# A change to a kernel

A Trainium2 kernel in raw Bass. Each change is traced through the code before it is run; then its result is given, and at the end why.

## The inputs

From the reference program:

~~~python
kernel_name = 'mk_prb_d4_jaxref_r8_775e81'
~~~

The reference program's inputs, by name, type and shape:

~~~text
L0_attn_inputs: float32 [16, 256, 128]
L0_attn_W_in: float32 [128, 512]
L0_attn_K_conv: float32 [4, 1, 256]
L0_attn_b_conv: float32 [256]
L0_attn_W_x: float32 [128, 96]
L0_attn_W_dt: float32 [64, 256]
L0_attn_b_dt: float32 [256]
L0_attn_A_log: float32 [256, 16]
L0_attn_D: float32 [256]
L0_attn_W_out: float32 [256, 128]
L0_attn_b_out: float32 [128]
L0_ffn_norm_weight: float32 [128]
L0_ffn_router_weight: float32 [16, 128]
L0_ffn_router_bias: float32 [16]
L0_ffn_fc1_weight: float32 [12, 512, 128]
L0_ffn_fc1_bias: float32 [12, 512]
L0_ffn_fc2_weight: float32 [12, 128, 512]
L0_ffn_fc2_bias: float32 [12, 128]
L0_ffn_constant_vectors: float32 [2, 128]
L1_attn_Wq: float32 [128, 128]
L1_attn_bq: float32 [128]
L1_attn_Wk: float32 [128, 128]
L1_attn_bk: float32 [128]
L1_attn_Wv: float32 [128, 128]
L1_attn_bv: float32 [128]
L1_attn_Wo: float32 [128, 128]
L1_attn_bo: float32 [128]
L1_ffn_w1: float32 [8, 352, 128]
L1_ffn_w2: float32 [8, 128, 352]
L1_ffn_w3: float32 [8, 352, 128]
L1_ffn_new_w1: float32 [1, 352, 128]
L1_ffn_new_w2: float32 [1, 128, 352]
L1_ffn_new_w3: float32 [1, 352, 128]
L1_ffn_gate_weight: float32 [8, 128]
L1_ffn_new_gate_weight: float32 [1, 128]
L1_ffn_gate_bias: float32 [1]
L2_attn_w_qkv: float32 [128, 384]
L2_attn_b_qkv: float32 [384]
L2_attn_a_q: float32 [8, 16]
L2_attn_b_q: float32 [16, 8]
L2_attn_a_v: float32 [8, 16]
L2_attn_b_v: float32 [16, 8]
L2_attn_w_proj: float32 [128, 128]
L2_attn_b_proj: float32 [128]
L2_ffn_ln_g: float32 [128]
L2_ffn_ln_b: float32 [128]
L2_ffn_attn_w: float32 [128, 128]
L2_ffn_attn_b: float32 [128]
L2_ffn_gate_w: float32 [128, 8]
L2_ffn_w1: float32 [8, 128, 512]
L2_ffn_b1: float32 [8, 512]
L2_ffn_w2: float32 [8, 512, 128]
L2_ffn_b2: float32 [8, 128]
L2_ffn_next_w: float32 [128, 128]
L2_ffn_next_b: float32 [128]
L3_attn_ln_g: float32 [128]
L3_attn_ln_b: float32 [128]
L3_attn_W_in: float32 [128, 640]
L3_attn_b_in: float32 [640]
L3_attn_W_out: float32 [256, 128]
L3_attn_b_out: float32 [128]
L3_attn_gamma_q: float32 [128]
L3_attn_beta_q: float32 [128]
L3_attn_gamma_k: float32 [128]
L3_attn_beta_k: float32 [128]
L3_ffn_wg: float32 [128, 8]
L3_ffn_w1: float32 [8, 128, 512]
L3_ffn_b1: float32 [8, 512]
L3_ffn_w2: float32 [8, 512, 128]
L3_ffn_b2: float32 [8, 128]
~~~

## The kernel

This version passes the check below. Parts that the changes do not touch are left out, as marked.

~~~python
from collections import namedtuple
from contextlib import ExitStack, contextmanager
import concourse.bass as bass
from concourse import mybir
F32 = mybir.dt.float32
BF16 = mybir.dt.bfloat16
I32 = mybir.dt.int32
ALU = mybir.AluOpType
ACT = mybir.ActivationFunctionType
AX_X = mybir.AxisListType.X
P = 128
D = 128
# ... lines 13 to 23 left out
DI, DS, DTR, TAPS = 256, 16, 64, 4
DC = DI // P
# ... lines 26 to 300 left out
def mamba_front(nc, g, t, u, gate_d, delta, bc_d, r, disp, ybuf, scattered, f):
# ... lines 302 to 308 left out
    with section(nc, "front", *ROUTE, "xz_ready", "gate_ready", "gate_out0", "gate_out1", "act_done", "biased",
                 "b_out_in", "near_in", "delta_in", "dt_ready", "dtx_done", "z_ready", "zb_done", "bc_done",
                 "bc_out0", "bc_out1", "abs_done", "exp_done", "ln_done", "delta_done", "neg_a") as s:
        gate = s.sb("gate", [P, 2, DC, T])
# ... lines 313 to 316 left out
        b_dt = s.sb("b_dt", [P, DC])
# ... lines 318 to 323 left out
        e = s.sb("e", [P, DC, N])
# ... lines 325 to 335 left out
        with nc.Block() as block:
# ... lines 337 to 373 left out
            def _(pe):
# ... lines 375 to 386 left out
                def steps(ch):
# ... lines 388 to 392 left out
                    for c in range(DC):
# ... lines 394 to 396 left out
                for b in range(BATCH):
# ... lines 398 to 406 left out
                    for c in range(DC):
# ... lines 408 to 412 left out
                    for c in range(DC):
# ... lines 414 to 424 left out
            def _(act):
# ... lines 426 to 437 left out
                for b in range(BATCH):
# ... lines 439 to 447 left out
                    for c in range(DC):
                        ins = nc.scalar.activation(u[:, c, b * T:(b + 1) * T], g.ps[:, 2 * p, c * T:(c + 1) * T],
                                                   ACT.Silu, bias=f.bc[:, c:c + 1])
                    ins.then_inc(s.act_done, 1)
                nc.scalar.preload_act_table_set("natural_log_exp_and_others")
                exponent(0)
                exponent(1)
                logarithm(0)
                absolute(BESIDE)
                exponent(2)
                logarithm(1)
                absolute(BESIDE + 1)
                for ch in range(3, NCH):
                    exponent(ch)
                    logarithm(ch - 1)
                    if ch == BESIDE:
                        absolute(BESIDE + 2)
                act.wait_ge(f.scan_in, 48)
                nc.scalar.activation(f.a_neg[:], f.a_neg[:], ACT.Exp).then_inc(s.neg_a, 1)
                logarithm(NCH - 1)
            @block.vector
            def _(dve):
                def take(ch):
                    dve.wait_ge(s.dt_ready, ch + 1)
                    if ch >= 2:
                        dve.wait_ge(s.z_ready, ch - 1)
                        dve.wait_ge(bc_out[ch % 2], ch // 2 * 16)
                    nc.vector.tensor_copy(dtx[:, ch % 2], g.ps[:, dt_bank(ch), :]).then_inc(s.dtx_done, 1)
                    nc.vector.tensor_copy(bc[:, ch % 2], g.ps[0:W, bc_bank(ch), :]).then_inc(s.bc_done, 1)
                def give(ch):
                    dve.wait_ge(s.z_ready, ch + 1)
                    for c in range(DC):
                        ins = nc.vector.tensor_scalar(delta[:, c, cols(ch)], g.ps[:, z_bank(ch) + c, :], b_dt[:, c:c + 1],
                                                      None, ALU.add)
                    ins.then_inc(s.zb_done, 1)
                def finish(ch):
                    dve.wait_ge(s.ln_done, ch + 1)
                    d = delta[:, :, cols(ch)]
                    nc.vector.scalar_tensor_tensor(out=d, in0=d, scalar=0.0, in1=e[:, :, cols(ch)],
                                                   op0=ALU.max, op1=ALU.add).then_inc(s.delta_done, 1)
                job.vector(dve)
                dve.wait_ge(s.b_out_in, 16)
                nc.vector.tensor_tensor(g.x[:], g.x[:], b_out[:, None, :].to_broadcast([P, NT, D]),
                                        ALU.add).then_inc(s.biased, 1)
                dve.wait_ge(s.delta_in, 64)
                take(0)
                for ch in range(1, BESIDE):
                    give(ch - 1)
                    take(ch)
                give(BESIDE - 1)
                take(BESIDE)
                take(BESIDE + 1)
                give(BESIDE)
                give(BESIDE + 1)
                take(BESIDE + 2)
                finish(0)
                finish(1)
                give(BESIDE + 2)
                for ch in range(2, NCH - 1):
                    finish(ch)
                dve.wait_ge(s.neg_a, 1)
                nc.vector.tensor_scalar(f.a_neg[:], f.a_neg[:], -1.0, None, ALU.mult).then_inc(s.neg_a, 1)
                finish(NCH - 1)
def mamba_scan(nc, g, t, u, gate_d, delta, bc_d, disp, ybuf, r, scattered, f):
    TT = 2 * T
    NB = N // TT
    NQ = NB * DS
    NU = NQ * DC
    DA, E0_BANK, BO, E1_BANK = 0, 4, 5, 7
    Y_BANK = (3, 6)
    PIECES = TT // P
    RING, HELD = 3, 4
    NE, CT = E0 - FIRST_MLP0, CAP0 // P
    W2, B1, B2, WN = FC * P, 2 * FC * P, 2 * FC * P + FC, 2 * FC * P + FC + D
    FIRST, SPACING = NT - SCATTERED_IN_FRONT + 3, 6
    TURN, UP0, UP1, DOWN0, DOWN1 = 0, 2, 4, 6, 7
    A_TURN, A_UP0, A_UP1 = 2, 4, 6
    GRP, SLOTS = 4, 4
    NGRP = NT // GRP
    Q_GATHER = FIRST + SPACING * (NE - 1) + 11
# ... lines 528 to 534 stand in the diff
        d_diag = s.sb("d_diag", [P, DC, P])
        exp_centre = s.sb("exp_centre", [P, 1])
        du = s.sb("du", [P, 2, DC, TT])
        b_rows = s.sb("b_rows", [P, HELD, TT])
        c_rows = s.sb("c_rows", [P, HELD, TT])
        hc = s.sb("hc", [P, RING, TT])
        yg = s.sb("yg", [P, DC, TT])
        gate = s.sb("gate", [P, DC, TT])
        ew = s.sb("ew", [P, 2, WN])
        exin = s.sb("exin", [P, 2, CT, D])
        ext = s.sb("ext", [P, CAP0])
        eht = s.sb("eht", [P, FC, CAP0])
        eyo = s.sb("eyo", [P, CT, D])
        free = g.xn_t[:].rearrange("p (k t) -> p k t", t=TT)
        bu, h = free[:, 0:HELD], free[:, HELD:HELD + 3]
        gb = g.xn[:].rearrange("p (j k i) d -> p j k i d", j=SLOTS, k=2)
        gathered = s.sems[:NGRP]
        weighted, weighted_bank = (s.weighted0, s.weighted1), (E0_BANK, E1_BANK)
        ew_in, ex_in = (s.ew_in0, s.ew_in1), (s.ex_in0, s.ex_in1)
        b_in, c_in = (s.b_in0, s.b_in1, s.b_in2, s.b_in3), (s.c_in0, s.c_in1, s.c_in2, s.c_in3)
        def span(b):
# ... lines 556 to 561 stand in the diff
        def due(q):
            if q < Q_GATHER:
                return 0
            return min(2 * NT, -(-(q - Q_GATHER + 1) * 2 * NT // (Q_LAST - 4 - Q_GATHER)))
        def combined_at(q):
            return range(due(q - 3) // (2 * GRP), due(q - 2) // (2 * GRP)) if 0 <= q < NQ else range(0)
        last_groups = range(due(NQ - 3) // (2 * GRP), NGRP)
        with nc.Block() as block:
            @block.sync
            def _(sp):
                def load_gate(b):
                    if b >= 1:
                        sp.wait_ge(s.yg_ready, b * DC)
                    sp.dma_start(gate[:], gate_d[:, :, span(b)]).then_inc(s.gate_in, 16)
                def load_b(q):
                    if q >= NQ:
                        return
                    b, n = divmod(q, DS)
                    if q >= HELD:
                        sp.wait_ge(s.bu_made, (q - HELD + 1) * DC)
                    sp.dma_start(b_rows[:, q % HELD], bc_d[:, n, span(b)].to_broadcast([P, TT])).then_inc(b_in[q % HELD], 16)
                def load_c(q):
                    if q >= NQ:
# ... lines 585 to 591 stand in the diff
                    if e >= 2:
                        sp.wait_ge(s.y_ready, e - 1)
                    sp.dma_start(ew[:, e % 2], t["f0_packed"][e]).then_inc(ew_in[e % 2], 16)
                def load_tokens(e):
                    if e >= 2:
                        sp.wait_ge(s.turned, e - 1)
                    sp.dma_start(exin[:, e % 2], disp[e * CAP0:(e + 1) * CAP0, :].rearrange("(t p) d -> p t d", p=P)
                                 ).then_inc(ex_in[e % 2], 16)
                def store_result(e):
                    sp.wait_ge(s.y_out, e + 1)
                    sp.dma_start(ybuf[e * CAP0:(e + 1) * CAP0, :].rearrange("(t p) d -> p t d", p=P),
                                 eyo[:]).then_inc(s.stored, 16)
                for q in range(HELD):
                    load_b(q)
                    load_c(q)
                load_gate(0)
                load_weights(0)
                load_weights(1)
                for q in range(NQ):
                    b, n = divmod(q, DS)
                    load_b(q + HELD)
                    load_c(q + HELD)
                    if q == FIRST - 2:
                        sp.wait_ge(scattered, 2 * NT * 16)
                        load_tokens(0)
                        load_tokens(1)
                    e = phase(q, TURN + 1)
                    if e is not None and e + 2 < NE:
                        load_tokens(e + 2)
                    e = phase(q, DOWN1 + 2)
                    if e is not None:
                        store_result(e)
                        if e + 2 < NE:
                            load_weights(e + 2)
                    if b >= 1 and n == 2:
                        load_gate(b)
            @block.gpsimd
            def _(pool):
                nc.gpsimd.memset(exp_centre[:], EXP_CENTRE).then_inc(s.zeroed, 1)
# ... lines 631 to 636 stand in the diff
                    if n == 0:
                        pool.wait_ge(s.stored, NE * 16)
                    if n % (2 * GRP) == 0 and j >= SLOTS:
                        for choice in range(2):
                            pool.wait_ge(weighted[choice], j - SLOTS + 1)
                    pool.indirect_dma_start(gb[:, j % SLOTS, k, i % GRP, :], None, ybuf,
                                            bass.IndirectOffsetOnAxis(ap=r.rows_i[:, k, i:i + 1], axis=0),
                                            bounds_check=ybuf.shape[0] - 1, oob_is_err=False).then_inc(gathered[j], 16)
                for c in range(DC):
                    inputs(0, c)
                for q in range(NQ):
                    b, n = divmod(q, DS)
                    if n == 0:
                        pool.wait_ge(s.du_ready, (b + 1) * DC)
                    pool.wait_ge(b_in[q % HELD], (q // HELD + 1) * 16)
                    for c in range(DC):
                        i = q * DC + c
                        if i >= HELD:
# ... lines 655 to 660 stand in the diff
                        i = SCATTERED_IN_FRONT + q
                        scatter(nc, pool, scattered, g.xn, disp, r, 2, range(i, i + 1))
                    for n in range(due(q - 1), due(q)):
                        fetch(n)
            @block.tensor
            def _(pe):
                def skip_term(b, c):
                    if b >= 1:
                        pe.wait_ge(s.yg_ready, (b - 1) * DC + c + 1)
                    if b == 0 and c == 0:
                        pe.wait_ge(s.skip_made, DC)
# ... lines 672 to 678 stand in the diff
                    if k == 0:
                        pe.wait_ge(s.yg_ready, (b + 1) * DC)
                        if b >= 1:
                            pe.wait_ge(s.o_taken, b)
                        if b == NB - 1:
                            pe.wait_ge(s.combined, 2 * NGRP)
                    out = g.ps[:, BO, k * D:(k + 1) * D]
                    for c in range(DC):
                        nc.tensor.matmul(out, yg[:, c, k * P:(k + 1) * P], w_out[:, c, :], start=(c == 0), stop=False)
                    nc.tensor.matmul(out, g.ident[:], g.x[:, b * PIECES + k, :], start=False,
                                     stop=True).then_inc(s.o_ready, 1)
                def expert(q, part):
                    for half, offset in ((0, DOWN0), (1, DOWN1)):
                        e = phase(q, offset)
                        if e is None:
                            continue
                        pe.wait_ge(s.act_done, (e + 1) * FC)
                        i = 2 * half + part
                        out = g.ps[:, E1_BANK, i * D:(i + 1) * D]
                        for f in range(FC):
                            ins = nc.tensor.matmul(out, eht[:, f, i * P:(i + 1) * P],
                                                   ew[:, e % 2, W2 + f * P:W2 + (f + 1) * P], start=(f == 0),
                                                   stop=(f == FC - 1))
                        if i == CT - 1:
                            ins.then_inc(s.y_ready, 1)
                    for half, offset in ((0, UP0), (1, UP1)):
                        e = phase(q, offset)
                        if e is None:
                            continue
                        if half == 0 and part == 0:
                            pe.wait_ge(ew_in[e % 2], (e // 2 + 1) * 16)
                            pe.wait_ge(s.xt_ready, e + 1)
                        if half == 0 and part == 1 and e >= 1:
                            pe.wait_ge(s.y_out, e)
                        if half == 1:
                            pe.wait_ge(s.act_done, e * FC + part + 1)
                        f = 2 * half + part
                        nc.tensor.matmul(g.ps[:, (E0_BANK, E1_BANK)[part], :], ew[:, e % 2, f * P:(f + 1) * P], ext[:],
                                         start=True, stop=True).then_inc(s.h_ready, 1)
                    e = phase(q, TURN)
                    if e is not None and part == 1:
                        pe.wait_ge(ex_in[e % 2], (e // 2 + 1) * 16)
                        if e >= 1:
                            pe.wait_ge(s.act_done, e * FC)
                        for i in range(CT):
                            ins = nc.tensor.transpose(g.ps[:, E0_BANK, i * P:(i + 1) * P], exin[:, e % 2, i, :],
                                                      g.ident[:])
                        ins.then_inc(s.turned, 1)
                for q in range(NQ):
                    b, n = divmod(q, DS)
                    if n == 1:
                        skip_term(b, 1)
                    if q >= 1:
                        sum_states(2 * q - 1)
                    expert(q, 0)
                    if n == 0:
                        skip_term(b, 0)
                    sum_states(2 * q)
                    if b >= 1 and 2 <= n < 2 + PIECES:
                        project(b - 1, n - 2)
                    expert(q, 1)
                sum_states(NU - 1)
                for k in range(PIECES):
                    project(NB - 1, k)
            @block.scalar
            def _(act):
                act.wait_ge(s.zeroed, 2)
                def decay(i):
                    q, c = divmod(i, DC)
                    b, n = divmod(q, DS)
                    if i >= RING:
                        act.wait_ge(s.scan_done, i - RING + 1)
                    nc.scalar.activation(inner(g.ps[:, DA + i % RING, :]), inner(delta[:, c, span(b)]), ACT.Exp,
                                         scale=a_neg[:, c, n:n + 1], bias=exp_centre[:]).then_inc(s.da_ready, 1)
                def take_out(b):
                    act.wait_ge(s.o_ready, (b + 1) * PIECES)
                    nc.scalar.copy(rows(g.x[:, b * PIECES:(b + 1) * PIECES, :]), g.ps[:, BO, :]).then_inc(s.o_taken, 1)
                def expert(q):
                    e = phase(q, A_TURN)
                    if e is not None:
                        act.wait_ge(s.turned, e + 1)
                        if e >= 1:
                            act.wait_ge(s.h_ready, e * FC)
                        nc.scalar.copy(ext[:], g.ps[:, E0_BANK, :]).then_inc(s.xt_ready, 1)
                    for half, offset in ((0, A_UP0), (1, A_UP1)):
                        e = phase(q, offset)
                        if e is None:
                            continue
                        for f, at in ((2 * half, E0_BANK), (2 * half + 1, E1_BANK)):
                            act.wait_ge(s.h_ready, e * FC + f + 1)
                            if e >= 1 and f == 0:
                                act.wait_ge(s.y_ready, e)
                            nc.scalar.activation(eht[:, f, :], g.ps[:, at, :], ACT.Gelu,
                                                 bias=ew[:, e % 2, B1 + f:B1 + f + 1]).then_inc(s.act_done, 1)
                def weigh(j, k):
                    act.wait_ge(gathered[j], 2 * GRP * 16)
                    if j == 0:
                        act.wait_ge(s.y_out, NE)
                    else:
                        act.wait_ge(s.combined, 2 * (j - 1) + k + 1)
                    for i in range(GRP):
                        ins = nc.scalar.activation(g.ps[:, weighted_bank[k], i * D:(i + 1) * D],
                                                   gb[:, j % SLOTS, k, i, :], ACT.Copy,
                                                   scale=r.w[:, k, j * GRP + i:j * GRP + i + 1])
                    ins.then_inc(weighted[k], 1)
                def skip_scale(c):
                    nc.scalar.activation(d_diag[:, c, :], g.ident[:], ACT.Copy,
                                         scale=d_col[:, c:c + 1]).then_inc(s.skip_made, 1)
                for q in range(NQ):
                    b, n = divmod(q, DS)
                    decay(2 * q)
                    if q == 0:
                        for c in range(DC):
                            skip_scale(c)
                    for j in combined_at(q - 1):
                        weigh(j, 1)
                    decay(2 * q + 1)
                    if b >= 1 and n == 2 + PIECES:
                        take_out(b - 1)
                    expert(q)
                    for j in combined_at(q):
                        weigh(j, 0)
                for j in combined_at(NQ - 1):
                    weigh(j, 1)
                for j in last_groups:
                    for k in range(2):
                        weigh(j, k)
                take_out(NB - 1)
            @block.vector
            def _(dve):
                v = nc.vector
                v.memset(g.ps[:, DA:DA + RING, :].rearrange("p k (n t) -> p (k n) t", t=T)[:, :, 0:1], 0.0
                         ).then_inc(s.zeroed, 1)
                def unit(i):
# ... lines 813 to 822 stand in the diff
                    v.tensor_tensor(hc[:, i % RING], h[:, i % 3], c_rows[:, q % HELD], ALU.mult).then_inc(s.hc_ready, 1)
                def gated(b, c):
                    dve.wait_ge(s.sum_done, ((b + 1) * DS - 1) * DC + c + 1)
                    if c == 0:
                        dve.wait_ge(s.gate_in, (b + 1) * 16)
                        if b >= 1:
                            dve.wait_ge(s.o_ready, b * PIECES)
                    v.tensor_tensor(yg[:, c], g.ps[:, Y_BANK[c], :], gate[:, c], ALU.mult).then_inc(s.yg_ready, 1)
                def take_result(e):
                    dve.wait_ge(s.y_ready, e + 1)
                    if e >= 1:
                        dve.wait_ge(s.stored, e * 16)
                    v.tensor_tensor(eyo[:], g.ps[:, E1_BANK, :].rearrange("p (t d) -> p t d", d=D),
                                    ew[:, e % 2, None, B2:B2 + D].to_broadcast([P, CT, D]), ALU.add).then_inc(s.y_out, 1)
                def combine(j, k):
                    dve.wait_ge(weighted[k], j + 1)
                    n = 2 * j + k
                    if n:
                        dve.wait_ge(s.combined, n)
                    dve.wait_ge(s.o_taken, min((j + 1) * GRP // PIECES, NB - 1))
                    xs = rows(g.x[:, j * GRP:(j + 1) * GRP, :])
                    v.tensor_tensor(xs, g.ps[:, weighted_bank[k], :], xs, ALU.add).then_inc(s.combined, 1)
                for q in range(NQ):
                    b, n = divmod(q, DS)
                    unit(2 * q)
                    if b >= 1 and n == 0:
                        gated(b - 1, 0)
                    e = phase(q, DOWN1 + 1)
                    if e is not None:
                        take_result(e)
                    for j in combined_at(q - 1):
                        combine(j, 0)
                    unit(2 * q + 1)
                    if b >= 1 and n == 0:
                        gated(b - 1, 1)
                    for j in combined_at(q - 1):
                        combine(j, 1)
                for j in combined_at(NQ - 1):
                    for k in range(2):
                        combine(j, k)
                for j in last_groups:
                    for k in range(2):
                        combine(j, k)
                for c in range(DC):
                    gated(NB - 1, c)
SCATTERED_IN_FRONT = 28
def scatter(nc, pool, done, src, disp, r, top, tiles=range(NT)):
    for i in tiles:
        for k in range(top):
            pool.indirect_dma_start(disp, bass.IndirectOffsetOnAxis(ap=r.scat_i[:, k, i:i + 1], axis=0),
                                    src[:, i, :], None, bounds_check=disp.shape[0] - 1,
                                    oob_is_err=False).then_inc(done, 16)
ROUTE = ("r_in", "r_iota", "r_step", "r_shift", "r_exp", "r_chosen", "r_pos", "r_placed", "r_done")
def routing(nc, g, s, sb, t, title, n_exp, top, cap, first, r, banks=(1, 2), scale=None):
    E, K = n_exp, top
    LB, (POS, TOT) = 7, banks
    biased = title in ("route0", "route1")
    bias = r.bias if title == "route0" else sb("bias", [P, E])
    rev = sb("rev", [P, E])
    lg = sb("lg", [P, NT, E])
    p = sb("p", [P, NT, E])
    tmp = sb("tmp", [P, NT, E])
    oh = sb("onehot", [P, K, NT, E])
    chosen = sb("chosen", [P, NT, E], BF16)
    mx = sb("mx", [P, NT])
    val = sb("val", [P, K, NT])
    rm = sb("rm", [P, K, NT])
    sm = sb("sm", [P, NT])
    tot = sb("tot", [P, E, NT])
    inc = sb("inc", [P, E, NT])
    cont = sb("cont", [P, E, NT])
    pos = sb("pos", [P, NT, E])
    slot = sb("slot", [P, K, NT])
    keep = sb("keep", [P, K, NT])
    scat = sb("scat", [P, K, NT])
    cnt = sb("cnt", [P, E])
    cnt_i = sb("cnt_i", [P, E], I32)
    n_tiles = sb("n_tiles", [P, E])
    ends = sb("ends", [P, E])
    ones_e = sb("ones_e", [P, E])
# ... lines 903 to 1257 left out
def gated_and_experts(nc, g, t, out, disp, ybuf, r):
# ... lines 1259 to 1265 left out
    HELD = 3
# ... lines 1267 to 1271 left out
    with section(nc, "gau", *ROUTE, *names, "w_in", "xs_ready", "turned", "xt_ready",
                 "z_ready", "u_ready", "v_ready", "z_done", "u_done", "v_done", "vb_done", "scaled", "qk_ready",
                 "s_ready", "relu_done", "a_ready", "o_ready", "g_ready", "f_ready", "f_taken", "x_step", "biased", "marked", "cleared", "scattered",
# ... lines 1275 to 1311 left out
        exin = s.sb("exin", [P, HELD, CT, ROW])
# ... lines 1313 to 1325 left out
        with nc.Block() as block:
            @block.sync
            def _(sp):
# ... lines 1329 to 1331 left out
                def load_tokens(e):
                    if e >= HELD:
                        for p in range(2):
                            sp.wait_ge(stored[p], landed(p, e - HELD + 1))
                    sp.dma_start(exin[:, e % HELD], disp[e * CAP3:(e + 1) * CAP3, :].rearrange("(t p) d -> p t d", p=P)
                                 ).then_inc(ex_in[e % HELD], 16)
                sp.wait_ge(s.scattered, NT * 16)
                for e in range(HELD):
                    load_tokens(e)
                for e in range(E3):
                    if e + 2 < E3:
                        load_weights(e + 2)
                    if e + HELD < E3:
                        load_tokens(e + HELD)
# ... lines 1346 to 1359 left out
            def _(pool):
# ... lines 1361 to 1372 left out
                for c in range(NC):
                    lo, n = CUTS[c % 2]
                    pool.wait_ge(s.y_out, c + 1)
                    for i in range(n):
                        place = exin[:, c // 2 % HELD, lo + i, ID:ID + 1].bitcast(I32)
# ... lines 1378 to 1380 left out
            def _(pe):
# ... lines 1382 to 1425 left out
                def values(b):
# ... lines 1427 to 1435 left out
                    ins.then_inc(s.o_ready, 1)
# ... lines 1437 to 1443 left out
                def turn_tokens(c):
# ... lines 1445 to 1448 left out
                    pe.wait_ge(ex_in[e % HELD], (e // HELD + 1) * 16)
# ... lines 1450 to 1453 left out
                    for i in range(n):
                        ins = nc.tensor.transpose(g.ps[:, TY_BANK, i * P:(i + 1) * P], exin[:, e % HELD, lo + i, 0:D],
# ... lines 1456 to 1509 left out
            def _(act):
# ... lines 1511 to 1542 left out
                def silu_v(b):
# ... lines 1544 to 1546 left out
                    if b >= 2:
                        act.wait_ge(s.o_ready, b - 1)
# ... lines 1549 to 1585 left out
            def _(dve):
# ... lines 1587 to 1590 left out
                def attend(b):
# ... lines 1592 to 1594 left out
                    if b >= 1:
                        dve.wait_ge(s.o_ready, b)
# ... lines 1597 to 1618 left out
                def gated(b):
                    dve.wait_ge(s.o_ready, b + 1)
# ... lines 1621 to 1770 left out
def attention(nc, g, title, prologue, project, wv, bv, wo, bo, q_parts, k_parts, causal, scale, moe=None, disp=None,
# ... lines 1772 to 1776 left out
    RING = 4
# ... lines 1778 to 1797 left out
    with section(nc, title, *names, *PROJECT, "w_in", "filled", "ones_set", "consts", "biased", "qk_in0", "qk_in1", "qk_in2", "qk_in3",
                 "mx_in0", "mx_in1", "m_ready", "m_taken", "m_step", "nm_ready", "turned_nm", "mt_ready",
                 "s_ready", "p_ready", "pv_done", "o_taken", "ot_turned", "r_step", "n_done", "back_turned",
# ... lines 1801 to 1867 left out
        pr = s.sb("pr", [P, RING, 2, W])
# ... lines 1869 to 1888 left out
        def last_sums():
            return range(sum(len(due_sums(step)) for step in steps), 2 * NT) if moe else []
# ... lines 1891 to 1900 left out
        with nc.Block() as block:
# ... lines 1902 to 1954 left out
            def _(pe):
# ... lines 1956 to 2007 left out
                def values(gi, k):
                    b, jg = divmod(gi, NG)
                    if k == 0:
                        if jg == 0:
                            pe.wait_ge(s.vx_ready, b + 1)
                        if gi >= 1:
                            pe.wait_ge(s.o_taken, gi)
                        pe.wait_ge(s.p_ready, 2 * gi + 2)
                    q0 = k * P if causal else 0
                    for r in range(4):
                        i, half = 2 * gi + r // 2, r % 2
                        ins = nc.tensor.matmul(g.ps[r * 32:(r + 1) * 32, O_BANK, q0:T],
                                               vx[:, b % 2, k, 4 * jg + r, :],
                                               pr[:, i % RING, half, k * T:k * T + T - q0],
# ... lines 2022 to 2024 left out
                def turn_outputs(b, q):
                    pe.wait_ge(s.o_taken, (b + 1) * NG)
# ... lines 2027 to 2066 left out
                for step in steps:
                    b, j = divmod(step, PAIRS)
                    if (moe or dense) and step == MID:
                        pe.wait_ge(s.m_taken, MID + LEAD)
                        pe.wait_ge(s.p_ready, MID)
                        pe.wait_ge(s.o_taken, MID // 2 - 1)
# ... lines 2073 to 2091 left out
            def _(act):
# ... lines 2093 to 2096 left out
                def exponent(i):
                    act.wait_ge(s.s_ready, i + 1)
                    if i >= RING:
                        act.wait_ge(s.pv_done, i // 2 - 1)
                    at = 2 * s_slot(i)
                    nc.scalar.activation(pr[:, i % RING], g.ps[:, at:at + 2, 0:W], ACT.Exp,
                                         scale=scale).then_inc(s.p_ready, 1)
                def take_outputs(gi):
                    act.wait_ge(s.pv_done, gi + 1)
                    nc.scalar.copy(ot[:, gi // NG % 2, gi % NG, :], g.ps[:, O_BANK, 0:T]).then_inc(s.o_taken, 1)
# ... lines 2107 to 2462 left out
def layer0(nc, g, t, x_in):
    with ExitStack() as l:
# ... lines 2465 to 2467 left out
        gate_d = nc.dram_tensor("gate0", (P, DC, N), F32, kind="Internal").ap()
        bc_d = nc.dram_tensor("states0", (1, 2 * DS, N), F32, kind="Internal").ap()
        m = l.enter_context(section(nc, "moe0", "scattered", "taps_in", "taps_scaled", "scan_in", "bias_in"))
        u = l.enter_context(nc.sbuf_tensor("u", [P, DC, N], F32))
        delta = l.enter_context(nc.sbuf_tensor("delta", [P, DC, N], F32))
# ... lines 2473 to 2482 left out
        f.a_neg = l.enter_context(nc.sbuf_tensor("a_neg", [P, DC, DS], F32))
        f.d_col = l.enter_context(nc.sbuf_tensor("d_col", [P, DC], F32))
        f.w_out = l.enter_context(nc.sbuf_tensor("w_out_m", [P, DC, D], F32))
        with ExitStack() as c:
            f.bc = c.enter_context(nc.sbuf_tensor("b_conv", [P, DC], F32))
# ... lines 2488 to 2517 left out
        g.before = sb("before", [P, P], BF16)
# ... lines 2519 to 2531 left out
def layouts(i):
# ... lines 2533 to 2546 left out
    o["m_a_log"] = c(np.asarray(i["L0_attn_A_log"]).reshape(DC, P, DS).transpose(1, 0, 2))
    o["m_d"] = cols(i["L0_attn_D"])
    o["m_w_out"] = c(np.asarray(i["L0_attn_W_out"]).reshape(DC, P, D).transpose(1, 0, 2))
# ... lines 2550 to 2621 left out
~~~

## The check

Each version is built for the chip and then run in the instruction-level simulator with its race detector on. The run must end, and the outputs must be finite and agree with the reference within bounds. A version can fail by a data race, a semaphore race, a deadlock, NaN or inf, wrong values, a read of memory that it has not written, or a refusal by the build. The simulator fills memory that was never written with NaN and refuses most reads of bytes that still belong to an earlier tile.

## Change 1, to the kernel above

~~~diff
--- before.py
+++ after.py
@@ -528,7 +528,7 @@
     Q_LAST = NQ - 3
     names = [f"gathered{j}" for j in range(NGRP)]
     with section(nc, "scan", *names, "skip_made", "zeroed", "du_ready", "bu_made",
-                 "da_ready", "scan_done", "hc_ready", "sum_done", "yg_ready", "o_ready", "o_taken",
+                 "da_ready", "scan_done", "hc_ready", "hc_pool", "sum_done", "yg_ready", "o_ready", "o_taken",
                  "gate_in", "b_in0", "b_in1", "b_in2", "b_in3", "c_in0", "c_in1", "c_in2", "c_in3", "ew_in0", "ew_in1", "ex_in0", "ex_in1", "turned", "xt_ready", "h_ready",
                  "act_done", "y_ready", "y_out", "stored", "weighted0", "weighted1", "combined") as s:
         a_neg, d_col, w_out = f.a_neg, f.d_col, f.w_out
@@ -556,6 +556,12 @@
             return slice(b * TT, (b + 1) * TT)
         def inner(ap):
             return ap.rearrange("p (k t) -> p k t", t=T)[:, :, 1:T]
+        def by_pool(i):
+            return i % 8 == 5
+        def read_by_pool(i):
+            return sum(by_pool(k) for k in range(i))
+        def read_by_vector(i):
+            return i - read_by_pool(i)
         def phase(q, offset):
             e, rest = divmod(q - FIRST - offset, SPACING)
             return e if rest == 0 and 0 <= e < NE else None
@@ -585,7 +591,9 @@
                         return
                     b, n = divmod(q, DS)
                     if q >= HELD:
-                        sp.wait_ge(s.hc_ready, (q - HELD + 1) * DC)
+                        sp.wait_ge(s.hc_ready, read_by_vector((q - HELD + 1) * DC))
+                        if read_by_pool((q - HELD + 1) * DC):
+                            sp.wait_ge(s.hc_pool, read_by_pool((q - HELD + 1) * DC))
                     sp.dma_start(c_rows[:, q % HELD], bc_d[:, DS + n, span(b)].to_broadcast([P, TT])
                                  ).then_inc(c_in[q % HELD], 16)
                 def load_weights(e):
@@ -631,6 +639,14 @@
                 def inputs(b, c):
                     nc.gpsimd.tensor_tensor(du[:, b % 2, c], delta[:, c, span(b)], u[:, c, span(b)],
                                             ALU.mult).then_inc(s.du_ready, 1)
+                def read_out(i):
+                    q = i // DC
+                    pool.wait_ge(s.scan_done, i + 1)
+                    pool.wait_ge(c_in[q % HELD], (q // HELD + 1) * 16)
+                    if i >= RING:
+                        pool.wait_ge(s.sum_done, i - RING + 1)
+                    nc.gpsimd.tensor_tensor(hc[:, i % RING], h[:, i % 3], c_rows[:, q % HELD],
+                                            ALU.mult).then_inc(s.hc_pool, 1)
                 def fetch(n):
                     i, k = divmod(n, 2)
                     j = i // GRP
@@ -655,6 +671,8 @@
                             pool.wait_ge(s.scan_done, i - HELD + 1)
                         nc.gpsimd.tensor_tensor(bu[:, i % HELD], b_rows[:, q % HELD], du[:, b % 2, c],
                                                 ALU.mult).then_inc(s.bu_made, 1)
+                        if i >= 2 and by_pool(i - 2):
+                            read_out(i - 2)
                     if n in (5, 9) and b + 1 < NB:
                         inputs(b + 1, (n - 5) // 4)
                     if q < NT - SCATTERED_IN_FRONT:
@@ -672,7 +690,10 @@
                     nc.tensor.matmul(g.ps[:, Y_BANK[c], :], d_diag[:, c, :], u[:, c, span(b)], start=True, stop=False)
                 def sum_states(i):
                     q, c = divmod(i, DC)
-                    pe.wait_ge(s.hc_ready, i + 1)
+                    if by_pool(i):
+                        pe.wait_ge(s.hc_pool, read_by_pool(i + 1))
+                    else:
+                        pe.wait_ge(s.hc_ready, read_by_vector(i + 1))
                     nc.tensor.matmul(g.ps[:, Y_BANK[c], :], g.ident[:], hc[:, i % RING], start=False,
                                      stop=(q % DS == DS - 1)).then_inc(s.sum_done, 1)
                 def project(b, k):
@@ -813,10 +834,14 @@
                     q, c = divmod(i, DC)
                     dve.wait_ge(s.da_ready, i + 1)
                     dve.wait_ge(s.bu_made, i + 1)
+                    if i >= 3 and by_pool(i - 3):
+                        dve.wait_ge(s.hc_pool, read_by_pool(i - 2))
                     v.tensor_tensor_scan(h[:, i % 3], g.ps[:, DA + i % RING, :], bu[:, i % HELD], 0.0,
                                          ALU.mult, ALU.add).then_inc(s.scan_done, 1)
+                    if by_pool(i):
+                        return
                     dve.wait_ge(s.scan_done, i + 1)
-                    if c == 0:
+                    if c == 0 or by_pool(i - 1):
                         dve.wait_ge(c_in[q % HELD], (q // HELD + 1) * 16)
                     if i >= RING:
                         dve.wait_ge(s.sum_done, i - RING + 1)
~~~

### Trace

1. The hunks, in order.
   - The section gains the semaphore `hc_pool`.
   - `by_pool`, `read_by_pool` and `read_by_vector` are added. They split the unit index i.
   - `load_c` on sync now waits on `hc_ready` and `hc_pool` before it rewrites `c_rows[:, q % 4]`.
   - `read_out` on gpsimd reads `h[:, i % 3]` and `c_rows`, writes `hc[:, i % 3]`, and increments `hc_pool`.
   - The Pool loop calls `read_out(i - 2)` after the `bu` product of i.
   - `sum_states` on tensor picks its semaphore by i.
   - `unit` on vector waits on `hc_pool` before the scan when i-3 was Pool's, returns early for Pool's units, and has a wider `c_in` condition.

2. Which units move? With DC = 2, `i % 8 == 5` gives i = 5, 13, 21 and so on, so c = 1 and q = 2, 6, 10. NU = NB * 16 * 2 is a multiple of 32, so NU-1 has remainder 7 and the last moved unit is NU-3. `read_out(NU-3)` runs at Pool's i = NU-1, the last trip of its loop. No unit is left without a writer. Since the first moved unit, 5, is read at Pool's i = 7, `i >= 2` drops nothing.

3. Do the counts agree? `read_by_pool(i)` counts units below i.
   - For sum_states(5), `hc_pool >= read_by_pool(6)` = 1, the first Pool increment.
   - For sum_states(4), `hc_ready >= read_by_vector(5)` = 5, units 0 to 4.
   - For sum_states(6), `read_by_vector(7)` = 7-1 = 6, units 0 to 4 and 6.
   - For sum_states(13), `read_by_pool(14)` = 2.
   - For the last, NU-1, all Vector units are counted.
   
   Each semaphore has one incrementing engine, so no wait can be met by a different producer's increment.

4. Can `hc` be overwritten early? Unit 5 uses slot 2, last written by Vector's unit 2 and read by sum 2. Pool executes `pool.wait_ge(s.sum_done, i - RING + 1)`, which is 3, so sum 2 has finished. Unit 8 on Vector rewrites slot 2 and waits for `sum_done >= 6`. Sum 5 had itself waited for `hc_pool >= 1`, so Pool's write and PE's read both come first.

5. Can scan 8 overwrite `h[:, 2]` while Pool reads it for unit 5? The new line waits for `hc_pool >= read_by_pool(i - 2)` = read_by_pool(6) = 1. Unit 16 waits for read_by_pool(14) = 2. The forward direction is `pool.wait_ge(s.scan_done, i + 1)` = 6, which is scan 5's completion. That access is closed both ways.

6. The early return skips `dve.wait_ge(s.scan_done, i + 1)`. Does scan 6 then lose an order on slot 0? Its last reader is the Vector product of unit 3. Unit 4 waited for `scan_done >= 5` after that product was issued, and the Trainium skill describes Vector as a strict FIFO. Scan 7 rewrites slot 1, read by product 4; unit 6's wait for `scan_done >= 7` lies between. Scan 6 does not read scan 5's output, because its initial value is 0.0 and its inputs are DA and `bu`. Product 6 still waits for scan 6.

7. `c_rows`: product 5 belongs to q = 2, slot 2. Pool waits for `c_in[2] >= 16` itself. The refill is load_c(6), which waits for `hc_ready >= read_by_vector(6)` = 5 and `hc_pool >= 1`, covering units 0 to 5. load_c(4) needs read_by_vector(2) = 2, and read_by_pool(2) = 0 skips the Pool wait. In the middle, load_c(10) needs units 0 to 13: 12 and 2. For Vector, i-1 being Pool's means i is even, so c = 0 already and the extra condition changes nothing. Vector's odd units keep the wait of their even partner. A second fill of a slot cannot confuse a `c_in` wait, since the refill waits for the read.

8. Is `read_out` legal on gpsimd? The operands `hc`, `h` and `c_rows` are all [P, TT] slices of SBUF. `h` is a view of the same `g.xn_t` into which Pool already writes `bu`. No PSUM operand appears. Across consecutive Pool instructions, nothing that `read_out` reads was written by Pool, and the partitions match one to one. The Trainium skill's warning on differing Q7 cores is not met.

9. Deadlock at Pool: `read_out(5)` stands after bu(7). It waits for scan 5, sum 2 and c_in. Scan 5 needs `bu_made >= 6`, already issued. Sum 2 needs product 2. da 5 waits for scan 2. None of these needs Pool beyond bu 7. In general, `read_out(i)` comes after bu(i+2), and scan i needs only bu(i).

10. Does Vector get stuck? Scan i+3 waits for the `hc_pool` of unit i, but it also waits for `bu_made >= i + 4`, which Pool produces later in its queue than `read_out(i)`. The new wait adds no dependence further ahead. Product i+3 waits for sum i, with the same answer.

11. PE stands in its loop q+1 at sum(2q+1), which needs Pool's loop q+1, c = 1. Before that come Pool's fetches of loop q. Could they wait for something behind PE? The first fetch is at loop Q_GATHER and waits for `stored >= NE * 16`. The last store falls in sync's loop FIRST + 6(NE-1) + 9 = Q_GATHER - 2. There load_c needs at most unit 2(Q_GATHER-2)+1, read by Pool in loop Q_GATHER-1, before any fetch. The stored result needs PE's DOWN1 loop, Q_GATHER-4, also earlier.

12. Later fetches wait for `weighted` of group j-4. `combined_at` lets Act and Vector handle a group only two or three loops after Pool fetched it. Those engines' scans, decays and products in such loops need only Pool work already implied by `bu_made`, by step 10. PE's projects at n = 2 and 3 pass sum(32b+5) in loop 16b+3, needing Pool's loop 16b+3, which waits for scan 32b+5 of loop 16b+2. Act takes that output at n = 4, so nothing turns round. sync waits for `scattered` in loop FIRST-2; Pool issues the last scatter in loop NT-29, before FIRST-2 = NT-27, and rows for four further q are already loaded.

13. The values are the same product of the same two operands, in float32. `gated` still waits for `sum_done`, which PE increments in order whatever the source was. `s.sems[:NGRP]` is still the gathered list, because `hc_pool` is inserted after `*names`. One more semaphore is small against the 256 on the core, of which some are reserved; the section's own code is left out.

14. Weighing: no fault was found. The riskiest access is Pool's read of `h[:, i % 3]` against scan i+3, closed by `dve.wait_ge(s.hc_pool, read_by_pool(i - 2))`. Next is the `c_rows` refill, closed by the second wait in `load_c`. The remaining doubt lies in a cycle through the fetches, where only the lags were traced. The forecast is a pass.

Verdict before the run: it passes the check (chance of passing: 92 in 100).

### Result

The version passed the check. It also gave the right result on a Trainium2 chip.

## Why change 1 passed

A near version deadlocked:

~~~text
DeadlockException: Deadlock detected!
simulate(): machine quiescent with 11 timeline(s) still parked — deadlock:
  Core 0: PE is stuck at I-4128 (Matmult, kernel.py:697): scan_hc_pool (Sem124) is 31 and must be >= 32. Everything found on this core that adds to it has run; PL I-3053 (TensorTensor, kernel.py:648) is the last in program order.
  Core 0: SP is stuck at I-6668 (EventSemaphore, just after kernel.py:597): barrier_Pool_Activation_PE_DVE_SP_release (Sem97) is 0 and must be >= 1. PL I-6671 (EventSemaphore, just before kernel.py:54) would add 4, but comes 1 instruction after I-6670, where PL is stuck; 17 more instructions would add to it.
[cut]
~~~

From that version to this one:

~~~diff
--- before.py
+++ after.py
@@ -558,5 +558,5 @@
             return ap.rearrange("p (k t) -> p k t", t=T)[:, :, 1:T]
         def by_pool(i):
-            return i % 8 == 7
+            return i % 8 == 5
         def read_by_pool(i):
             return sum(by_pool(k) for k in range(i))
~~~

The weak place is the tail. Pool calls `read_out(i - 2)` only under `if i >= 2 and by_pool(i - 2)`, two units late, and no call follows the loop. Units NU-2 and NU-1 therefore can never be read by Pool. NU is NB * 16 * 2, a multiple of 32, so those units have remainders 6 and 7 modulo 8.

`return i % 8 == 5` makes NU-3 the last Pool unit. It is served at Pool's i = NU-1, its last trip. With `return i % 8 == 7`, unit NU-1 belonged to Pool and its call would have come at i = NU+1. Vector skips it too, by `if by_pool(i): return`.

The message fits: PE is at the `sum_states` matmul with `scan_hc_pool` at 31 and 32 needed, after all Pool increments have run. Thirty-two Pool units at one in eight give NU = 256, so the missing one is unit 255. The SP barrier line is likely a consequence.

The deciding rule comes from the code: each unit given to Pool must be reached by the delayed call. The message confirms it. The `h` slot stays safe through `dve.wait_ge(s.hc_pool, read_by_pool(i - 2))`.

The trace in hindsight. The forecast was right. Step 2 decided it: the last Pool unit is NU-3, read at i = NU-1, so no unit lacks a writer.

Step 12 is false in "PE's projects at n = 2 and 3" and "Act takes that output at n = 4". `weigh` fills GRP * D = 512 columns of a bank, and `sum_states` adds TT columns into a whole bank, so TT is 512 and PIECES is 4. The projects run at n = 2 to 5 and `take_out` at n = 6. The order argued there still stands.

The open doubt about a cycle through the fetches is settled by the simulator run for the simulator, and by the correct chip run for that run. Step 13 left the section's own code unseen.

To carry over. When work is moved to another engine and issued a fixed number of units late inside the loop, check that the last unit assigned to it is still reached before the loop ends, or is drained afterwards.
